# A change to a kernel

A Trainium2 kernel in raw Bass. Each change is traced through the code before it is run; then its result is given, and at the end why.

## The inputs

From the reference program:

~~~python
kernel_name = 'mk_perceiver_d1_seqx_r8_17d38c'
~~~

The reference program's inputs, by name, type and shape:

~~~text
x: float32 [16, 64, 256]
ctx_1024: float32 [16, 1601, 128]
L0_xattn_Wq: float32 [256, 2048]
L0_xattn_Wk: float32 [128, 2048]
L0_xattn_Wv: float32 [128, 2048]
L0_xattn_Wo: float32 [2048, 256]
L0_xattn_gq: float32 [128]
L0_xattn_gk: float32 [128]
L0_attn_W_qkv: float32 [256, 768]
L0_attn_W_out: float32 [256, 256]
L0_attn_b_out: float32 [256]
L0_ffn_W_gate: float32 [16, 256]
L0_ffn_W_qkv: float32 [768, 256]
~~~

## The kernel

This version passes the check below. Parts that the changes do not touch are left out, as marked.

~~~python
from collections import namedtuple
from contextlib import ExitStack
import concourse.bass as bass
import numpy as np
from concourse import mybir
from concourse.alu_op_type import AluOpType as ALU
F32 = mybir.dt.float32
F32R = mybir.dt.float32r
BF16 = mybir.dt.bfloat16
I32 = mybir.dt.int32
ACT = mybir.ActivationFunctionType
AX = mybir.AxisListType
ABSMAX = bass.bass_isa.ReduceOp.absmax
B, SQ, DIM = 16, 64, 256
SKV, CD = 1601, 128
H, D = 16, 128
INNER = H * D
HS, DS = 16, 16
P = 128
WC = DIM // P
NPAIR = B // 2
HQ = H * SQ
NT = -(-SKV // P)
ROWS = -(-SKV // NT)
FULL = SKV // NT
REST = SKV - FULL * NT
TP = 2 * NT
BANK = 512
# ... lines 29 to 33 left out
EPS = 1e-5
# ... lines 35 to 38 left out
CREDIT = 64
# ... lines 40 to 52 left out
def at(i, per, k):
    return per * i + (CREDIT + k)
class Shared:
    pass
def semaphores(nc, ctx, tag, names):
    return namedtuple(tag, names)(*(ctx.enter_context(nc.semaphore(f"{tag}_{n}")) for n in names.split()))
def alone(eng, sem):
    eng.sem_inc(sem, 1)
def over(ap, n):
    return ap.unsqueeze(len(ap.shape)).broadcast_to([*ap.shape, n])
def inverse_root_start(nc, dve, sem, x, total, n):
    nc.vector.tensor_scalar(x, total, 1.0 / n, EPS, ALU.mult, ALU.add).then_inc(sem, 1)
def inverse_root_guess(nc, act, S, i, log, y, x):
    act.wait_ge(S.x, at(i, 1, 1))
    nc.scalar.activation(log, x, ACT.Ln).then_inc(S.log, 1)
    act.wait_ge(S.log, at(i, 1, 1))
    nc.scalar.activation(y, log, ACT.Exp, scale=-0.5).then_inc(S.guess, 1)
def inverse_root_end(nc, dve, S, i, y, u, x, out):
    dve.wait_ge(S.guess, at(i, 1, 1))
    nc.vector.scalar_tensor_tensor(u, y, -0.5, y, ALU.mult, ALU.mult).then_inc(S.newton, 1)
    dve.wait_ge(S.newton, at(i, 2, 1))
    nc.vector.tensor_tensor(u, u, x, ALU.mult).then_inc(S.newton, 1)
    dve.wait_ge(S.newton, at(i, 2, 2))
    nc.vector.scalar_tensor_tensor(out, u, 1.5, y, ALU.add, ALU.mult).then_inc(S.root, 1)
ROOT = "x log guess newton root"
def primed(nc, ctx, plain, *loops):
    zero, made = semaphores(nc, ctx, *plain), [semaphores(nc, ctx, *group) for group in loops]
    sems = [(sem, 0) for sem in zero] + [(sem, CREDIT) for group in made for sem in group]
    def prime(eng, first):
        for sem, value in sems[first::5]:
            eng.sem_clear(sem)
            if value:
                eng.sem_inc(sem, value)
    with nc.Block() as block:
        @block.sync
        def _(sp):
            prime(sp, 0)
        @block.scalar
        def _(act):
            prime(act, 1)
        @block.vector
        def _(dve):
            prime(dve, 2)
        @block.gpsimd
        def _(pool):
            prime(pool, 3)
        @block.tensor
        def _(pe):
            prime(pe, 4)
    return (zero, *made)
def context_of(T):
    return T.raw[0:ROWS, :].rearrange("p (b t c) -> p b t c", b=2, c=CD)
def load_context(nc, sp, T, dram, i, b, sems):
    raw, rows = context_of(T), dram["ctx_1024"]
    one = rows[bass.ds(2 * i + b, 1)] if not isinstance(i, int) else rows[2 * i + b:2 * i + b + 1]
    sp.dma_start(raw[0:FULL, b, :, :], one[:, 0:FULL * NT, :].rearrange("n (p t) c -> p (n t) c", t=NT)).then_inc(sems[0], 16)
    sp.dma_start(raw[FULL:ROWS, b, 0:REST, :], one[:, FULL * NT:SKV, :]).then_inc(sems[1], 16)
PREP_SEMS = ("x gains wk wq0 wq1 wq2 wq3 consts gprod gmax made stats moments centred lnT lnTh lnTl wkT wkTh wkTl wqh wql "
             "wkh wkl zeroed context")
Q_SLOTS = 3
X_SLOTS = 2 * BANK // DIM
ITEM_SEMS = "q square qgh qgl total log y half newton root qw out"
def queries(nc, T, psum, dram):
    psT, psK, psS, psO, psM = psum
# ... lines 117 to 123 stand in the diff
        stats, mv = sb("stats", [P, NPAIR, 6]), sb("mv", [P, NPAIR, 2])
        lx = sb("lx", [P, 5, NPAIR])
        xTh, xTl = sb("xTh", [P, WC, NPAIR * P], F32R), sb("xTl", [P, WC, NPAIR * P], F32R)
        square, log, half = sb("square", [P, 2, BANK]), sb("log", [P, BANK]), sb("half", [P, BANK])
        y, scaled, root = sb("y", [P, 2, BANK]), sb("scaled", [P, BANK]), sb("root", [P, BANK])
        qgh, qgl = sb("qgh", [P, Q_SLOTS, BANK], F32R), sb("qgl", [P, Q_SLOTS, BANK], F32R)
        S, L = primed(nc, ctx, ("query", PREP_SEMS + " " + ITEM_SEMS), ("queryln", ROOT))
        wq_there = (S.wq0, S.wq1, S.wq2, S.wq3)
        items = [(h, g) for h in range(H) for g in range(GROUPS)]
        turned = [(psK, 0), (psK, 1), (psS, 0), (psS, 1)]
        block = ctx.enter_context(nc.Block())
# ... lines 135 to 137 left out
        def quad(q):
            return slice(q * BANK, (q + 1) * BANK)
        def wq(q):
            size = WC * BANK
# ... lines 142 to 149 left out
        def _(sp):
            sp.dma_start(T.xs[:, :, :], dram["x"].rearrange("b q c -> (b q) c").rearrange("(n p) c -> p n c", p=P)).then_inc(S.x, 16)
            for q, sem in enumerate(wq_there):
                sp.dma_start(wq(q), dram["L0_xattn_Wq"].rearrange("(k p) n -> p k n", p=P)[:, :, quad(q)]).then_inc(sem, 16)
                if q == 0:
                    sp.dma_start(g2[:, 0:1], dram["L0_xattn_gq"].rearrange("(p a) -> p a", a=1)).then_inc(S.gains, 16)
                    sp.dma_start(g2[:, 1:2], dram["L0_xattn_gk"].rearrange("(p a) -> p a", a=1)).then_inc(S.gains, 16)
# ... lines 157 to 161 left out
        @block.gpsimd
        def _(pool):
            nc.gpsimd.memset(T.ident[:, :], 0.0).then_inc(S.consts, 1)
            pool.wait_ge(S.consts, 1)
            nc.gpsimd.affine_select(out=T.ident[:, :], in_=T.ident[:, :], compare_op=ALU.not_equal, fill=1.0,
# ... lines 167 to 173 stand in the diff
                if q == 0:
                    pool.wait_ge(S.gprod, 1)
                    nc.gpsimd.partition_all_reduce(gmax[:, 0:1], T.gcol[:, 0:1], P, ABSMAX).then_inc(S.gmax, 1)
            pool.wait_ge(S.wkh, 1)
            nc.gpsimd.tensor_tensor(T.wkl[:, :], wk, T.wkh[:, :].bitcast(F32), ALU.subtract).then_inc(S.wkl, 1)
# ... lines 179 to 181 left out
        def _(pe):
            pe.wait_ge(S.consts, 3)
# ... lines 184 to 204 left out
            def step(n, m, o):
                if n is not None:
# ... lines 207 to 212 left out
                    for k in range(WC):
                        for w, x in ((wqh, xTh), (wql, xTh), (wqh, xTl)):
                            last = nc.tensor.matmul(psK[:, n % 2, :], w[:, k, h * P:(h + 1) * P], x[:, k, g * BANK:(g + 1) * BANK],
# ... lines 216 to 218 left out
                if m is not None:
                    pe.wait_ge(S.square, m + 1)
                    if m >= 2:
                        pe.wait_ge(S.newton, m - 1)
                    nc.tensor.matmul(psS[:, m % 2, :], T.ones[:, :], square[:, m % 2, :], start=True, stop=True).then_inc(S.total, 1)
# ... lines 224 to 233 left out
        def _(act):
            nc.scalar.preload_act_table_set(LN_EXP)
            def wq_high(q):
                act.wait_ge(wq_there[q], 16)
                nc.scalar.activation(wqh[:, :, quad(q)], wq(q), ACT.Copy).then_inc(S.wqh, 1)
            inverse_root_guess(nc, act, L, 0, lx[:, 1, :], lx[:, 2, :], lx[:, 0, :])
            def wk_high(q):
                act.wait_ge(S.wkT, q + 1)
                nc.scalar.activation(wkTh[:, HB * q:HB * (q + 1), :], psO[:, q % 2, :].rearrange("p (h c) -> p h c", c=CD),
                                     ACT.Copy).then_inc(S.wkTh, 1)
# ... lines 244 to 246 left out
            for j in range(NPAIR // PW):
                bank, slot = turned[j]
                act.wait_ge(S.lnT, PW * (j + 1))
                nc.scalar.activation(xTh[:, :, j * PW * P:(j + 1) * PW * P], bank[:, slot, :].rearrange("p (k n) -> p k n", k=WC), ACT.Copy).then_inc(S.lnTh, 1)
# ... lines 251 to 254 left out
            nc.scalar.activation(T.wkh[:, :], wk, ACT.Copy).then_inc(S.wkh, 1)
            act.wait_ge(S.consts, 5)
            act.wait_ge(S.made, 1)
            def step(n, m, o):
                if n is not None:
# ... lines 260 to 262 left out
                    nc.scalar.activation(square[:, n % 2, :], psK[:, n % 2, :], ACT.Square).then_inc(S.square, 1)
                if o is not None:
                    act.wait_ge(S.log, o + 1)
                    if o >= 2:
                        act.wait_ge(S.root, o - 1)
                    nc.scalar.activation(y[:, o % 2, :], log[:, :], ACT.Exp, scale=-0.5).then_inc(S.y, 1)
                if n is not None:
                    if n >= Q_SLOTS:
                        act.wait_ge(S.qw, n - Q_SLOTS + 1)
                    nc.scalar.activation(qgh[:, n % Q_SLOTS, :], psK[:, n % 2, :], ACT.Copy, scale=T.gcol[:, 1:2]).then_inc(S.qgh, 1)
                if o is not None:
                    act.wait_ge(S.y, o + 1)
                    if o:
                        act.wait_ge(S.newton, o)
# ... lines 277 to 283 stand in the diff
            dve.wait_ge(S.x, 16)
            for i in range(NPAIR):
                nc.vector.bn_stats(stats[:, i, :], T.xs[:, i, :]).then_inc(S.stats, 1)
            for i in range(NPAIR):
                dve.wait_ge(S.stats, i + 1)
                nc.vector.bn_aggr(mv[:, i, :], stats[:, i, :]).then_inc(S.moments, 1)
            dve.wait_ge(S.moments, NPAIR)
            inverse_root_start(nc, dve, L.x, lx[:, 0, :], mv[:, :, 1:2].rearrange("p n a -> p (n a)"), 1)
            inverse_root_end(nc, dve, L, 0, lx[:, 2, :], lx[:, 3, :], lx[:, 0, :], lx[:, 4, :])
            dve.wait_ge(L.root, at(0, 1, 1))
            for i in range(NPAIR):
                if i >= X_SLOTS:
                    dve.wait_ge(S.lnT, i - X_SLOTS + 1)
                nc.vector.tensor_scalar(xn_of(i), T.xs[:, i, :], mv[:, i, 0:1], lx[:, 4, i:i + 1],
                                        ALU.subtract, ALU.mult).then_inc(S.centred, 1)
            def wk_low(q):
                dve.wait_ge(S.wkTh, q + 1)
                nc.vector.tensor_tensor(wkTl[:, HB * q:HB * (q + 1), :], psO[:, q % 2, :].rearrange("p (h c) -> p h c", c=CD),
                                        wkTh[:, HB * q:HB * (q + 1), :].bitcast(F32), ALU.subtract).then_inc(S.wkTl, 1)
            for q in range(2):
                wk_low(q)
            for j in range(NPAIR // PW):
# ... lines 306 to 308 left out
                nc.vector.tensor_tensor(xTl[:, :, cols], bank[:, slot, :].rearrange("p (k n) -> p k n", k=WC),
                                        xTh[:, :, cols].bitcast(F32), ALU.subtract).then_inc(S.lnTl, 1)
# ... lines 311 to 313 left out
            nc.vector.tensor_tensor(T.gcol[:, 0:1], g2[:, 0:1], g2[:, 1:2], ALU.mult).then_inc(S.gprod, 1)
            dve.wait_ge(S.gprod, 1)
            nc.vector.tensor_scalar(T.gcol[:, 1:2], T.gcol[:, 0:1], float(SCALE), None, ALU.mult).then_inc(S.made, 1)
            dve.wait_ge(S.made, 1)
            nc.vector.tensor_copy(T.identb[:, :], T.ident[:, :]).then_inc(S.made, 1)
            def step(n, m, o):
                if o is not None:
                    dve.wait_ge(S.half, o + 1)
                    if o:
                        dve.wait_ge(S.root, o)
                    nc.vector.scalar_tensor_tensor(scaled[:, :], psS[:, o % 2, :], float(D * EPS), half[:, :], ALU.add, ALU.mult).then_inc(S.newton, 1)
                if n is not None:
                    dve.wait_ge(S.qgh, n + 1)
                    nc.vector.scalar_tensor_tensor(qgl[:, n % Q_SLOTS, :], psK[:, n % 2, :], T.gcol[:, 1:2], qgh[:, n % Q_SLOTS, :].bitcast(F32),
                                                   ALU.mult, ALU.subtract).then_inc(S.qgl, 1)
                if o is not None:
                    dve.wait_ge(S.newton, o + 1)
                    nc.vector.scalar_tensor_tensor(root[:, :], scaled[:, :], 1.5, y[:, o % 2, :], ALU.subtract, ALU.mult).then_inc(S.root, 1)
                    dve.wait_ge(S.root, o + 1)
                    dve.wait_ge(S.qw, o + 1)
                    if o == GROUPS - 1:
                        dve.wait_ge(S.wkl, 1)
                    nc.vector.scalar_tensor_tensor(out(o), psO[:, o % 2, :].rearrange("p (m q) -> p m q", q=SQ), -1.0,
                                                   root[:, :].rearrange("p (m q) -> p m q", q=SQ), ALU.mult, ALU.mult).then_inc(S.out, 1)
            steps(step)
            dve.wait_ge(S.gmax, 1)
# ... lines 340 to 346 stand in the diff
        def sb(name, shape, dt=F32):
            return ctx.enter_context(nc.sbuf_tensor(f"c_{name}", shape, dt))
        raw = context_of(T)
        ch, cl = sb("ch", [ROWS, 2, NT, CD], F32R), sb("cl", [ROWS, 2, NT, CD], F32R)
# ... lines 351 to 362 stand in the diff
            return at(i, per * TP, per * t + (per if k is None else k))
        def batch_done(i, batch, per=1, k=None):
# ... lines 365 to 373 stand in the diff
            for t in range(LAG, TP if last else TP + LAG):
                yield tuple(u if not last or u < TP else None for u in (t, t + 2, t + 3, t + 4, t + 5))
        def pipeline(eng, emit, end=None, begin=None):
            for t in range(-5, LAG):
                emit(0, *(u if u >= 0 else None for u in (t, t + 2, t + 3, t + 4, t + 5)))
# ... lines 379 to 388 left out
        def out_half(i, batch, half):
            pair, b = i + batch // 2, batch % 2
            big = T.big[:, :].rearrange("p (n b m) -> p n b m", b=2, m=HQ)
            n = slice(pair, pair + 1) if isinstance(pair, int) else bass.ds(pair, 1)
            return big[:, n, b, half * BANK:(half + 1) * BANK].rearrange("p n m -> p (n m)")
        @block.sync
        def _(sp):
# ... lines 396 to 398 left out
            with sp.Fori(0, NPAIR - 1) as i:
                for b in range(2):
                    sp.wait_ge(S.ct, done(i, NT * (b + 1) - 1, 1))
                    alone(sp, W.passed)
                    sp.wait_ge(S.nat, batch_done(i, b, len(PIECES)))
                    load_context(nc, sp, T, dram, i + 1, b, loaded[b])
            sp.wait_ge(S.ct, done(NPAIR - 1, TP - 1, 1))
            sp.wait_ge(S.nat, batch_done(NPAIR - 1, 1, len(PIECES)))
            sp.dma_start(T.raw[:, 0:INNER], dram["L0_xattn_Wv"]).then_inc(W.wv, 16)
            sp.dma_start(T.raw[:, INNER:INNER + HB * DIM].rearrange("p (h n) -> p h n", n=DIM),
                         dram["L0_xattn_Wo"].rearrange("(h p) n -> p h n", p=P)[:, 0:HB, :]).then_inc(W.wo, 16)
            sp.wait_ge(W.wv, 16)
            sp.wait_ge(W.wo, 16)
        @block.tensor
        def _(pe):
            def key_chunk(i, k, c):
                slot = CT_SLOT[k % TP]
                if c == 0:
                    pe.wait_ge(S.ctl, done(i, k, 1))
                pe.wait_ge(S.ksq, done(i, k, KC, c - 1))
                cols = slice(c * BANK, (c + 1) * BANK)
                for n, (x, w) in enumerate(((cTh, T.wkh), (cTh, T.wkl), (cTl, T.wkh))):
                    last = nc.tensor.matmul(psK[0:ROWS, c % 2, :], x[:, slot, :], w[:, cols], start=(n == 0), stop=(n == 2))
                last.then_inc(S.kmm, 1)
            def score_half(i, s, half):
                slot, b = CT_SLOT[s % TP], s % TP // NT
                if s % NT == 0 and half == 0:
                    pe.wait_ge(S.qh, batch_done(i, s // NT, 2))
                    pe.wait_ge(S.ql, batch_done(i, s // NT, 2))
                pe.wait_ge(S.zz, done(i, s, 2, half - 1))
                cols = slice(half * BANK, (half + 1) * BANK)
                for n, (x, w) in enumerate(((cTh, qwh), (cTh, qwl), (cTl, qwh))):
                    last = nc.tensor.matmul(psS[0:ROWS, half, :], x[:, slot, :], w[:, b, cols], start=(n == 0), stop=(n == 2))
                last.then_inc(S.smm, 1)
            def weigh_half(i, v, half):
                batch, b, tile, rows = v // NT, v % TP // NT, v % NT, rows_of(v)
                if half == 0:
                    pe.wait_ge(S.pl, done(i, v, 1))
                    if tile == 0:
                        pe.wait_ge(S.nat, batch_done(i, batch, len(PIECES)))
                        pe.wait_ge(S.oev_a, batch_done(i, batch - 1))
                        pe.wait_ge(S.oev_d, batch_done(i, batch - 1))
                cols = slice(half * BANK, (half + 1) * BANK)
                for n, (x, w) in enumerate(((ch, ph), (ch, pl), (cl, ph))):
                    last = nc.tensor.matmul(psO[:, half, :], x[0:rows, b, tile, :], w[0:rows, v % 2, cols],
# ... lines 444 to 455 stand in the diff
                    if x % NT == 0:
                        pair, b = x // TP, x % TP // NT
# ... lines 458 to 463 stand in the diff
                    key_chunk(i, k, 0)
                if s is not None:
                    score_half(i, s, 0)
                if k is not None:
# ... lines 468 to 472 left out
                if v is not None:
                    weigh_half(i, v, 0)
                if k is not None:
                    key_chunk(i, k, 3)
# ... lines 477 to 489 stand in the diff
            nc.scalar.preload_act_table_set(LN_EXP)
            def square(i, k, c):
                act.wait_ge(S.kmm, done(i, k, KC, c + 1))
                act.wait_ge(S.ksum, done(i, k - 2, 2, c // 2 + 1))
# ... lines 494 to 500 stand in the diff
                nc.scalar.activation(ph[:, s % 2, :], prob[:, s % 2, :], ACT.Copy).then_inc(S.phi, 1)
            def query_high(i, batch, half):
                b = batch % 2
                heads = slice(half * H // 2, (half + 1) * H // 2)
                act.wait_ge(S.smm, done(i, NT * (batch - 1) - 1, 2))
                pair = i + batch // 2
                src = T.queries[:, bass.ds(pair, 1), b, heads, :] if not isinstance(pair, int) else T.queries[:, pair:pair + 1, b, heads, :]
                nc.scalar.activation(qwh[:, b, half * BANK:(half + 1) * BANK], src.rearrange("p n h q -> p (n h q)"), ACT.Copy).then_inc(S.qh, 1)
            def context_high(i, batch, piece):
                b = batch % 2
                if piece == 0:
                    for k2 in range(2):
                        act.wait_ge(loaded[b][k2], 16 * i + 16 * (batch // 2 + 1))
# ... lines 514 to 535 stand in the diff
                if v is not None and v % NT == NT - 1:
                    evacuate(i, v // NT)
                if v is not None:
                    batch, n = v // NT, v % NT
                    if batch and n in (0, 4):
                        logarithms(i, batch - 1, n // 4)
                    if batch and n in (1, 5):
                        inverses(i, batch - 1, n // 4)
                    if n in (6, 7) and more(i, batch + 1):
                        query_high(i, batch + 1, n - 6)
# ... lines 546 to 561 stand in the diff
                alone(act, W.passed)
                dst = out_half(i, batch, 0)
                nc.scalar.activation(dst, psO[:, 0, :], ACT.Copy).then_inc(S.oev_a, 1)
            def begin(n):
                if n in (0, 1):
# ... lines 567 to 571 left out
        def _(dve):
            def context_low(i, batch, piece):
                b = batch % 2
                dve.wait_ge(S.nath, batch_done(i, batch, len(PIECES), piece + 1))
                nc.vector.tensor_tensor(cl[:, b, PIECES[piece], :], raw[:, b, PIECES[piece], :],
                                        ch[:, b, PIECES[piece], :].bitcast(F32), ALU.subtract).then_inc(S.nat, 1)
            def query_low(i, batch, half):
                b = batch % 2
                heads, cols = slice(half * H // 2, (half + 1) * H // 2), slice(half * BANK, (half + 1) * BANK)
                dve.wait_ge(S.qh, batch_done(i, batch, 2, half + 1))
                dve.wait_ge(S.smm, done(i, NT * (batch - 1) - 1, 2))
                pair = i + batch // 2
                src = T.queries[:, bass.ds(pair, 1), b, heads, :] if not isinstance(pair, int) else T.queries[:, pair:pair + 1, b, heads, :]
                nc.vector.tensor_tensor(qwl[:, b, cols], src.rearrange("p n h q -> p (n h q)"), qwh[:, b, cols].bitcast(F32),
# ... lines 586 to 595 stand in the diff
                    dve.wait_ge(R.root, done(i, s, 1))
                    dve.wait_ge(S.acc, done(i, s - 2, 1))
# ... lines 598 to 604 stand in the diff
                nc.vector.tensor_copy(out_half(i, batch, 1), psO[:, 1, :]).then_inc(S.oev_d, 1)
# ... lines 606 to 613 stand in the diff
                    key_sums(i, k, 0)
                if x is not None:
                    dve.wait_ge(S.cth, done(i, x, 1))
                    dve.wait_ge(S.smm, done(i, x - ct_before(x), 2))
                    nc.vector.tensor_tensor(cTl[:, CT_SLOT[x % TP], :], psT[:, 0:ROWS], cTh[:, CT_SLOT[x % TP], :].bitcast(F32),
                                            ALU.subtract).then_inc(S.ctl, 1)
# ... lines 620 to 627 stand in the diff
                    evacuate(i, v // NT)
                if v is not None:
                    batch, n = v // NT, v % NT
                    if batch and n in (2, 6):
                        newton_start(i, batch - 1, n // 4)
# ... lines 633 to 639 left out
                newton_start(i, batch, half)
                newton_end(i, batch, half)
            def probs_low(i, s):
                dve.wait_ge(S.phi, done(i, s, 1))
                dve.wait_ge(S.vmm, done(i, s - 2, 1))
# ... lines 645 to 651 stand in the diff
                nc.vector.scalar_tensor_tensor(den[:, 3, :], den[:, 2, :], 2.0, den[:, 1, :], ALU.add, ALU.mult).then_inc(S.dfull, 1)
            def begin(n):
                if n in (0, 1):
                    query_low(0, 0, n)
                if n:
# ... lines 657 to 659 left out
        def _(pool):
            def step(i, v, s, r, k, x):
                if s is not None and s > 0:
                    low_and_sum(i, s - 1)
                elif s is None and v == TP - 2:
                    low_and_sum(i, TP - 1)
                if v is not None and v % NT in (4, 8) and v >= NT:
                    normalise(i, v // NT - 1, v % NT // 8)
            def normalise(i, batch, half):
                pool.wait_ge(S.dfull, batch_done(i, batch, 2, half + 1))
                pool.wait_ge((S.oev_a, S.oev_d)[half], batch_done(i, batch))
                out = out_half(i, batch, half)
                nc.gpsimd.tensor_tensor(out, out, den[:, 3, :], ALU.mult).then_inc(S.norm, 1)
            def low_and_sum(i, s):
                batch, rows = s // NT, rows_of(s)
                pool.wait_ge(S.phi, done(i, s, 1))
                if not at_end(i, s):
                    pool.wait_ge(S.vmm, done(i, s - 2, 1))
                    nc.gpsimd.tensor_tensor(pl[:, s % 2, :], prob[:, s % 2, :], ph[:, s % 2, :].bitcast(F32), ALU.subtract).then_inc(S.pl, 1)
                if s % NT == 0:
                    pool.wait_ge(S.den, batch_done(i, batch - 2, 2))
                    nc.gpsimd.tensor_tensor(acc[:, batch % 2, :], prob[:, s % 2, :], T.zero[0:ROWS, :].broadcast_to([ROWS, HQ]), ALU.add).then_inc(S.acc, 1)
                else:
                    pool.wait_ge(S.acc, done(i, s - 1, 1))
                    nc.gpsimd.tensor_tensor(acc[0:rows, batch % 2, :], acc[0:rows, batch % 2, :], prob[0:rows, s % 2, :], ALU.add).then_inc(S.acc, 1)
            pipeline(pool, step, normalise)
HEAD_SEMS = ("wo_next wo_rest wqkv vT vTh vTl woh wol wvo wvoh wvol oh ol out outT back x2 high low passed")
OUT_SEMS = "stats moments centred lnT lnTh lnTl qkvmm qkv_a qkv_b amax"
QUADS = H // HB
O_SLOTS = 4
def project(nc, T, psum, dram):
    psT, psK, psS, psO, psM = psum
    with ExitStack() as ctx:
        def sb(name, shape, dt=F32):
            return ctx.enter_context(nc.sbuf_tensor(f"o_{name}", shape, dt))
# ... lines 695 to 703 left out
        W, S, L = primed(nc, ctx, ("heads", HEAD_SEMS), ("out", OUT_SEMS), ("outln", ROOT))
        flat = T.qkv[:, :, :].rearrange("p n m -> p (n m)")
        wv = T.raw[:, 0:INNER].rearrange("p (h d) -> p h d", d=D)
# ... lines 707 to 741 left out
        def _(sp):
            wo = dram["L0_xattn_Wo"].rearrange("(h p) n -> p h n", p=P)
# ... lines 744 to 925 left out
def scores_pe(nc, pe, S, scores, qT, kbd, start=True):
# ... lines 927 to 963 left out
def self_attentions(nc, T, psum, dram):
    psT, psK, psS, psO, psM = psum
    with ExitStack() as ctx:
        def sb(name, shape, dt=F32):
            return ctx.enter_context(nc.sbuf_tensor(f"s_{name}", shape, dt))
# ... lines 969 to 978 left out
        prob, pT = sb("prob", [P, HS * SQ]), sb("pT", [P, HS // 2, P])
# ... lines 980 to 989 left out
        W, A, AS, G, GS, L = primed(nc, ctx, ("ws", "wout bout wgate wqkv gT gTe wT wTe m8 m2 sel causal maskb iota iotaf xb selb am amall sc stored passed"),
                                    ("att", ATT_SEMS), ("attsm", SM_SEMS), ("ffn", FFN_SEMS), ("ffnsm", SM_SEMS), ("ffnln", ROOT))
# ... lines 992 to 1182 left out
        def _(dve):
# ... lines 1184 to 1206 left out
            def step(a, f, g, z):
# ... lines 1208 to 1246 left out
                if f is not None:
                    dve.wait_ge(G.dup, at(f, 1, 1))
                    nc.vector.tensor_tensor(vbd2[:, :, 0:2 * DS].rearrange("p b (h d) -> p b h d", d=DS),
                                            ffn_dup.rearrange("p (b d) -> p b d", b=2).unsqueeze(2).broadcast_to([P, 2, 2, DS]),
                                            mask2[:, :].unsqueeze(1).unsqueeze(3).broadcast_to([P, 2, 2, DS]), ALU.mult).then_inc(GS.vbd, 1)
                if z is not None:
                    quantise(z)
                if a is not None:
                    pv, inv = values_and_inverse_dve(nc, dve, AS, a, att_pv, st)
                    nc.vector.scalar_tensor_tensor(o[:, :].rearrange("p (m h d) -> p m h d", h=2, d=DS), pv, sc[:, 1, 2:3], inv,
                                                   ALU.mult, ALU.mult).then_inc(A.o, 1)
                if f is not None:
                    softmax_dve(nc, dve, GS, f, ffn_scores.rearrange("p a n -> p (a n)"), prob2[:, :], st2)
                if a is not None:
# ... lines 1261 to 1263 left out
                    nc.vector.tensor_tensor(latents(a), att_proj, latents(a), ALU.add).then_inc(A.x3, 1)
                if a is not None:
                    dve.wait_ge(A.x3, at(a, 1, 1))
            def quantise(z):
# ... lines 1268 to 1270 left out
                nc.vector.tensor_scalar(e[:, :], e[:, :], 2.0 ** -6, 1.5 * 2.0 ** 20, ALU.max, ALU.mult).then_inc(A.magic, 1)
                dve.wait_ge(A.magic, at(z, 1, 1))
                nc.vector.tensor_tensor(u[:, :], u[:, :], e[:, :], ALU.add).then_inc(A.sum, 1)
                dve.wait_ge(A.sum, at(z, 1, 1))
                nc.vector.tensor_tensor(r8[:, :], u[:, :], e[:, :], ALU.subtract).then_inc(A.q8, 1)
            def block_diagonal(a, c):
                k8 = bf[:, (NC + c) * P:(NC + c + 1) * P].rearrange("p (b k) -> p b k", b=2).unsqueeze(2).broadcast_to([P, 2, HH, SQ])
                m8 = mask8[:, :].unsqueeze(1).unsqueeze(3).broadcast_to([P, 2, HH, SQ])
                nc.vector.tensor_tensor(k8bd[:, c, :, :, :], k8, m8, ALU.mult).then_inc(A.kbd, 1)
            def select_head(f):
                dve.wait_ge(G.mm, at(f, 3, 1))
                nc.vector.tensor_reduce(gs[:, 0:1], ffn_gate, AX.X, ALU.max).then_inc(G.gmax, 1)
                dve.wait_ge(G.gmax, at(f, 1, 1))
                nc.vector.tensor_scalar(gt[:, 3, :], ffn_gate, gs[:, 0:1], None, ALU.subtract).then_inc(G.gsub, 1)
                nc.vector.tensor_scalar(gt[:, 0, :], ffn_gate, gs[:, 0:1], None, ALU.is_ge).then_inc(G.eq, 1)
                dve.wait_ge(G.eq, at(f, 1, 1))
                nc.vector.tensor_tensor(gt[:, 1, :], gt[:, 0, :], iota[:, :], ALU.mult).then_inc(G.cand, 1)
# ... lines 1288 to 1292 left out
                nc.vector.tensor_reduce(gs[:, 2:3], gt[:, 4, :], AX.X, ALU.add).then_inc(G.gsum, 1)
                dve.wait_ge(G.gsum, at(f, 1, 1))
                nc.vector.reciprocal(gs[:, 3:4], gs[:, 2:3]).then_inc(G.gtop, 1)
            def selected(f):
                dve.wait_ge(G.ind, at(f, 1, 1))
                dve.wait_ge(G.q, at(f, 1, 1))
                nc.vector.tensor_tensor(kw[:, :].rearrange("p (h d) -> p h d", d=DS), psK[:, 0, DIM:2 * DIM].rearrange("p (h d) -> p h d", d=DS),
                                        over(gt[:, 2, :], DS), ALU.mult).then_inc(G.kw, 1)
                dve.wait_ge(G.mm, at(f, 3, 3))
                nc.vector.tensor_tensor(vw[:, :].rearrange("p (h d) -> p h d", d=DS), psK[:, 1, 0:DIM].rearrange("p (h d) -> p h d", d=DS),
                                        over(gt[:, 2, :], DS), ALU.mult).then_inc(G.vw, 1)
                dve.wait_ge(G.kw, at(f, 1, 1))
                nc.vector.tensor_reduce(ks[:, 0, :], kw[:, :].rearrange("p (h d) -> p d h", d=DS), AX.X, ALU.add).then_inc(G.ks, 1)
                dve.wait_ge(G.vw, at(f, 1, 1))
                nc.vector.tensor_reduce(ks[:, 1, :], vw[:, :].rearrange("p (h d) -> p d h", d=DS), AX.X, ALU.add).then_inc(G.vs, 1)
# ... lines 1308 to 1311 left out
                nc.vector.tensor_scalar(ks[:, 2, :], ks[:, 1, :], gs[:, 3:4], None, ALU.mult).then_inc(G.vtop, 1)
            pipeline(dve, step)
def build(nc, dram):
    with ExitStack() as ctx:
        def sb(name, shape, dt=F32):
            return ctx.enter_context(nc.sbuf_tensor(name, shape, dt))
        def pb(name, banks):
            return ctx.enter_context(nc.psum_tensor(name, [P, banks, BANK] if banks > 1 else [P, BANK], F32))
# ... lines 1320 to 1326 stand in the diff
            T.queries = T.big[:, :].rearrange("p (n b h q) -> p n b h q", n=NPAIR, b=2, q=SQ)
            T.raw = crossing.enter_context(nc.sbuf_tensor("raw", [P, 2 * NT * CD], F32))
            with ExitStack() as keys:
                T.wkh = keys.enter_context(nc.sbuf_tensor("wkh", [P, INNER], F32R))
                T.wkl = keys.enter_context(nc.sbuf_tensor("wkl", [P, INNER], F32R))
# ... lines 1332 to 1338 left out
def kernel(**inputs):
# ... lines 1340 to 1343 left out
    for name in _INS:
        a = np.ascontiguousarray(inputs[name])
        arrays[f"in_{name}"] = a
        dram[name] = nc.dram_tensor(f"in_{name}", a.shape, mybir.dt.from_np(a.dtype), kind="ExternalInput").ap()
    dram["out"] = nc.dram_tensor("out", (B, SQ, DIM), F32, kind="ExternalOutput").ap()
# ... lines 1349 to 1351 left out
~~~

## The check

Each version is built for the chip and then run in the instruction-level simulator with its race detector on. The run must end, and the outputs must be finite and agree with the reference within bounds. A version can fail by a data race, a semaphore race, a deadlock, NaN or inf, wrong values, a read of memory that it has not written, or a refusal by the build. The simulator fills memory that was never written with NaN and refuses most reads of bytes that still belong to an earlier tile.

## Change 1, to the kernel above

~~~diff
--- before.py
+++ after.py
@@ -117,7 +117,7 @@
     with ExitStack() as ctx:
         def sb(name, shape, dt=F32):
             return ctx.enter_context(nc.sbuf_tensor(f"q_{name}", shape, dt))
-        g2, gmax, eps = sb("g2", [P, 2]), sb("gmax", [P, 2]), sb("eps", [P, 1])
+        g2, gmax = sb("g2", [P, 2]), sb("gmax", [P, 2])
         wk, wq_last = T.queries[:, NPAIR - 1, :, :, :].rearrange("p b h q -> p (b h q)"), sb("wq", [P, WC, BANK])
         wqh, wql = sb("wqh", [P, WC, INNER], F32R), sb("wql", [P, WC, INNER], F32R)
         wkTh, wkTl = sb("wkTh", [P, H, CD], F32R), sb("wkTl", [P, H, CD], F32R)
@@ -167,7 +167,7 @@
                                     base=0, pattern=[[-1, P]], channel_multiplier=1).then_inc(S.consts, 1)
             nc.gpsimd.memset(T.ones[:, :], 1.0).then_inc(S.consts, 1)
             nc.gpsimd.memset(T.zero[:, :], 0.0).then_inc(S.consts, 1)
-            nc.gpsimd.memset(eps[:, :], EPS).then_inc(S.consts, 1)
+            nc.gpsimd.memset(T.eps[:, :], EPS).then_inc(S.consts, 1)
             for q in range(KC):
                 pool.wait_ge(S.wqh, q + 1)
                 nc.gpsimd.tensor_tensor(wql[:, :, quad(q)], wq(q), wqh[:, :, quad(q)].bitcast(F32), ALU.subtract).then_inc(S.wql, 1)
@@ -277,7 +277,7 @@
                     nc.scalar.activation(half[:, :], y[:, o % 2, :], ACT.Square, scale=float(np.sqrt(0.5 / D))).then_inc(S.half, 1)
                 if m is not None:
                     act.wait_ge(S.total, m + 1)
-                    nc.scalar.activation(log[:, :], psS[:, m % 2, :], ACT.Ln, scale=1.0 / D, bias=eps[:, :]).then_inc(S.log, 1)
+                    nc.scalar.activation(log[:, :], psS[:, m % 2, :], ACT.Ln, scale=1.0 / D, bias=T.eps[:, :]).then_inc(S.log, 1)
             steps(step)
         @block.vector
         def _(dve):
@@ -340,7 +340,8 @@
             nc.vector.tensor_scalar(gmax[:, 1:2], gmax[:, 0:1], -float(np.sqrt(D)), LIMIT, ALU.mult, ALU.add).then_inc(S.made, 1)
             dve.wait_ge(S.made, 3)
             nc.vector.tensor_scalar(T.shift[:, :], gmax[:, 1:2], 0.0, None, ALU.min).then_inc(S.made, 1)
-MAIN_SEMS = "ct cth ctl kmm ksq ksum smm zz expd phi pl acc vmm nath nat qh ql oev_a oev_d den dlog dinv dneg dfull norm"
+MAIN_SEMS = "ct cth ctl kmm ksq ksum smm zz expd phi pl acc vmm nath nat qh ql oev_a oev_d den dcopy dlog dinv dneg dfull norm"
+KEY_SEMS = "log guess half newton root"
 def cross_attention(nc, T, psum, dram):
     psT, psK, psS, psO, psM = psum
     with ExitStack() as ctx:
@@ -351,12 +352,12 @@
         cTh, cTl = sb("cTh", [CD, CT_SLOTS, ROWS], F32R), sb("cTl", [CD, CT_SLOTS, ROWS], F32R)
         qwh, qwl = sb("qwh", [CD, 2, HQ], F32R), sb("qwl", [CD, 2, HQ], F32R)
         sq = sb("sq", [ROWS, 2, INNER])
-        ss = sb("ss", [ROWS, 2, 6, H])
+        ss, lg = sb("ss", [ROWS, 2, H]), sb("lg", [ROWS, 2, 3, H])
         prob = sb("prob", [ROWS, 2, HQ])
         ph, pl = sb("ph", [ROWS, 2, HQ], F32R), sb("pl", [ROWS, 2, HQ], F32R)
         acc = sb("acc", [ROWS, 2, HQ])
         den = sb("den", [P, 4, BANK])
-        W, S, R = primed(nc, ctx, ("wc", "wv wo loaded00 loaded01 loaded10 loaded11 passed"), ("main", MAIN_SEMS), ("keyrms", ROOT))
+        W, S, R = primed(nc, ctx, ("wc", "wv wo loaded00 loaded01 loaded10 loaded11 passed"), ("main", MAIN_SEMS), ("keyrms", KEY_SEMS))
         loaded = ((W.loaded00, W.loaded01), (W.loaded10, W.loaded11))
         block = ctx.enter_context(nc.Block())
         def done(i, t, per, k=None):
@@ -365,9 +366,7 @@
             return at(i, 2 * per, per * batch + (per if k is None else k))
         def more(i, batch):
             return batch < 2 or not isinstance(i, int) or i < NPAIR - 1
-        psM_all, psT_all = psM[:, :], psT[:, :]
-        def den_bank(i, batch, half):
-            return psT_all if isinstance(i, int) and (i, batch, half) == (NPAIR - 1, 1, 1) else psM_all
+        key_half_square, key_product = psM[0:ROWS, 0:H], psM[0:ROWS, H:2 * H]
         def at_end(i, s):
             return isinstance(i, int) and i == NPAIR - 1 and s >= TP - 2
         def steps(i, last):
@@ -444,12 +443,12 @@
                                             start=(tile == 0 and n == 0), stop=(tile == NT - 1 and n == 2))
                 if half:
                     last.then_inc(S.vmm, 1)
-            def denominators(i, batch, half):
+            def denominators(i, batch, half, x):
                 if half == 0:
                     pe.wait_ge(S.acc, done(i, NT * (batch + 1) - 1, 1))
-                if den_bank(i, batch, half) is psM_all:
-                    pe.wait_ge(S.dneg, batch_done(i, batch, 2, half))
-                nc.tensor.matmul(den_bank(i, batch, half), T.ones[0:ROWS, :], acc[:, batch % 2, half * BANK:(half + 1) * BANK],
+                pe.wait_ge(S.ctl, done(i, x, 1))
+                pe.wait_ge(S.dcopy, batch_done(i, batch, 2, half))
+                nc.tensor.matmul(psT[:, :], T.ones[0:ROWS, :], acc[:, batch % 2, half * BANK:(half + 1) * BANK],
                                  start=True, stop=True).then_inc(S.den, 1)
             def step(i, v, s, r, k, x):
                 if x is not None:
@@ -458,6 +457,9 @@
                         for k2 in range(2):
                             pe.wait_ge(loaded[b][k2], 16 * i + 16 * (pair + 1))
                     pe.wait_ge(S.ctl, done(i, x - 1, 1))
+                    if v is not None and v >= NT and (v - 1) % NT in (NT - 1, 3):
+                        after = (v - 1) % NT == 3
+                        pe.wait_ge(S.dcopy, batch_done(i, (v - 1) // NT - after, 2, after + 1))
                     nc.tensor.transpose(psT[:, 0:ROWS], raw[:, x % TP // NT, x % NT, :],
                                         T.ident[0:ROWS, 0:ROWS]).then_inc(S.ct, 1)
                 if k is not None:
@@ -477,13 +479,14 @@
                 if v is not None:
                     weigh_half(i, v, 1)
                 if v is not None:
+                    newest = x if x is not None else TP - 1
                     if v % NT == NT - 1:
-                        denominators(i, v // NT, 0)
+                        denominators(i, v // NT, 0, newest)
                     elif v % NT == 3 and v > NT:
-                        denominators(i, v // NT - 1, 1)
+                        denominators(i, v // NT - 1, 1, newest)
             def end(i, batch, half):
                 if half:
-                    denominators(i, batch, half)
+                    denominators(i, batch, half, TP - 1)
             pipeline(pe, step, end)
         @block.scalar
         def _(act):
@@ -494,7 +497,18 @@
                 nc.scalar.activation(sq[:, k % 2, c * BANK:(c + 1) * BANK], psK[0:ROWS, c % 2, :], ACT.Square).then_inc(S.ksq, 1)
             def exponentials(i, s):
                 act.wait_ge(S.zz, done(i, s, 2))
-                nc.scalar.activation(prob[:, s % 2, :], prob[:, s % 2, :], ACT.Exp, bias=T.shift[0:ROWS, :]).then_inc(S.expd, 1)
+                nc.scalar.activation(prob[:, s % 2, :], prob[:, s % 2, :], ACT.Exp, bias=T.shift[0:ROWS, :], scale=-1.0).then_inc(S.expd, 1)
+            def key_log(i, r):
+                act.wait_ge(S.ksum, done(i, r, 2))
+                nc.scalar.activation(lg[:, r % 2, 0, :], ss[:, r % 2, :], ACT.Ln, scale=1.0 / D, bias=T.eps[0:ROWS, :]).then_inc(R.log, 1)
+            def key_guess(i, r):
+                act.wait_ge(R.log, done(i, r, 1))
+                act.wait_ge(R.root, done(i, r - 2, 1))
+                nc.scalar.activation(lg[:, r % 2, 1, :], lg[:, r % 2, 0, :], ACT.Exp, scale=-0.5).then_inc(R.guess, 1)
+            def key_half(i, r):
+                act.wait_ge(R.guess, done(i, r, 1))
+                act.wait_ge(R.root, done(i, r - 1, 1))
+                nc.scalar.activation(key_half_square, lg[:, r % 2, 1, :], ACT.Square, scale=float(np.sqrt(0.5 / D))).then_inc(R.half, 1)
             def probs_high(i, s):
                 act.wait_ge(S.expd, done(i, s, 1))
                 act.wait_ge(S.vmm, done(i, s - 2, 1))
@@ -514,22 +528,27 @@
                     act.wait_ge(S.vmm, done(i, NT * (batch - 1) - 1, 1))
                 nc.scalar.activation(ch[:, b, PIECES[piece], :], raw[:, b, PIECES[piece], :], ACT.Copy).then_inc(S.nath, 1)
             def step(i, v, s, r, k, x):
+                if v is not None and v >= NT and v % NT in (0, 4):
+                    totals(i, v // NT - 1, v % NT // 4)
                 e = s - 1 if s is not None and s > 0 else TP - 1 if s is None and v == TP - 2 else None
                 if e is not None:
                     exponentials(i, e)
                 if k is not None:
                     square(i, k, 0)
+                if r is not None:
+                    key_log(i, r)
                 if e is not None:
                     probs_high(i, e)
+                if r is not None:
+                    key_guess(i, r)
                 if k is not None:
                     square(i, k, 1)
+                if r is not None:
+                    key_half(i, r)
                 if x is not None:
                     act.wait_ge(S.ct, done(i, x, 1))
                     act.wait_ge(S.smm, done(i, x - ct_before(x), 2))
                     nc.scalar.activation(cTh[:, CT_SLOT[x % TP], :], psT[:, 0:ROWS], ACT.Copy).then_inc(S.cth, 1)
-                if r is not None:
-                    n = at(i, TP, r) - CREDIT
-                    inverse_root_guess(nc, act, R, n, ss[:, r % 2, 2, :], ss[:, r % 2, 3, :], ss[:, r % 2, 1, :])
                 if k is not None:
                     square(i, k, 2)
                     square(i, k, 3)
@@ -546,16 +565,21 @@
                     if n in CONTEXT_HIGH and more(i, batch + 1):
                         context_high(i, batch + 1, CONTEXT_HIGH.index(n))
             def end(i, batch, half):
+                totals(i, batch, half)
                 logarithms(i, batch, half)
                 inverses(i, batch, half)
+            def totals(i, batch, half):
+                act.wait_ge(S.den, batch_done(i, batch, 2, half + 1))
+                act.wait_ge(S.dneg, batch_done(i, batch, 2, half))
+                nc.scalar.activation(den[:, 0, :], psT[:, :], ACT.Copy).then_inc(S.dcopy, 1)
             def logarithms(i, batch, half):
-                act.wait_ge(S.den, batch_done(i, batch, 2, half + 1))
-                act.wait_ge(S.dinv, batch_done(i, batch, 2, half))
-                nc.scalar.activation(den[:, 0, :], den_bank(i, batch, half), ACT.Ln).then_inc(S.dlog, 1)
+                act.wait_ge(S.dcopy, batch_done(i, batch, 2, half + 1))
+                act.wait_ge(S.dfull, batch_done(i, batch, 2, half))
+                nc.scalar.activation(den[:, 2, :], den[:, 0, :], ACT.Ln).then_inc(S.dlog, 1)
             def inverses(i, batch, half):
                 act.wait_ge(S.dlog, batch_done(i, batch, 2, half + 1))
                 act.wait_ge(S.dfull, batch_done(i, batch, 2, half))
-                nc.scalar.activation(den[:, 1, :], den[:, 0, :], ACT.Exp, scale=-1.0).then_inc(S.dinv, 1)
+                nc.scalar.activation(den[:, 1, :], den[:, 2, :], ACT.Exp, scale=-1.0).then_inc(S.dinv, 1)
             def evacuate(i, batch):
                 act.wait_ge(S.vmm, done(i, NT * (batch + 1) - 1, 1))
                 act.wait_ge(S.ql, batch_done(i, batch, 2))
@@ -586,10 +610,18 @@
                                         ALU.subtract).then_inc(S.ql, 1)
             def key_sums(i, k, part):
                 dve.wait_ge(S.ksq, done(i, k, KC, 2 * part + 2))
-                dve.wait_ge(R.x, done(i, k - 2, 1))
-                nc.vector.tensor_reduce(ss[:, k % 2, 0, 8 * part:8 * part + 8],
+                dve.wait_ge(R.log, done(i, k - 2, 1))
+                dve.wait_ge(R.newton, done(i, k - 2, 1))
+                nc.vector.tensor_reduce(ss[:, k % 2, 8 * part:8 * part + 8],
                                         sq[:, k % 2, part * 2 * BANK:(part + 1) * 2 * BANK].rearrange("p (h d) -> p h d", d=D),
                                         AX.X, ALU.add).then_inc(S.ksum, 1)
+            def key_root(i, r):
+                dve.wait_ge(S.ksum, done(i, r, 2))
+                dve.wait_ge(R.half, done(i, r, 1))
+                nc.vector.scalar_tensor_tensor(key_product, ss[:, r % 2, :], float(D * EPS), key_half_square, ALU.add, ALU.mult).then_inc(R.newton, 1)
+                dve.wait_ge(R.newton, done(i, r, 1))
+                dve.wait_ge(S.zz, done(i, r - 2, 2))
+                nc.vector.scalar_tensor_tensor(lg[:, r % 2, 2, :], key_product, 1.5, lg[:, r % 2, 1, :], ALU.subtract, ALU.mult).then_inc(R.root, 1)
             def scale_scores(i, s, half):
                 cols = slice(half * BANK, (half + 1) * BANK)
                 if half == 0:
@@ -598,7 +630,7 @@
                 dve.wait_ge(S.smm, done(i, s, 2, half + 1))
                 nc.vector.tensor_tensor(prob[:, s % 2, cols].rearrange("p (h q) -> p h q", q=SQ),
                                         psS[0:ROWS, half, :].rearrange("p (h q) -> p h q", q=SQ),
-                                        over(ss[:, s % 2, 5, 8 * half:8 * half + 8], SQ), ALU.mult).then_inc(S.zz, 1)
+                                        over(lg[:, s % 2, 2, 8 * half:8 * half + 8], SQ), ALU.mult).then_inc(S.zz, 1)
             def evacuate(i, batch):
                 dve.wait_ge(S.vmm, done(i, NT * (batch + 1) - 1, 1))
                 alone(dve, W.passed)
@@ -606,8 +638,6 @@
             def step(i, v, s, r, k, x):
                 if r is not None:
                     key_sums(i, r, 1)
-                    dve.wait_ge(S.ksum, done(i, r, 2))
-                    inverse_root_start(nc, dve, R.x, ss[:, r % 2, 1, :], ss[:, r % 2, 0, :], D)
                 if s is not None:
                     scale_scores(i, s, 0)
                 if k is not None:
@@ -620,8 +650,7 @@
                 if s is not None:
                     scale_scores(i, s, 1)
                 if r is not None:
-                    n = at(i, TP, r) - CREDIT
-                    inverse_root_end(nc, dve, R, n, ss[:, r % 2, 3, :], ss[:, r % 2, 4, :], ss[:, r % 2, 1, :], ss[:, r % 2, 5, :])
+                    key_root(i, r)
                 if v is not None and at_end(i, v + 1) and v + 1 < TP:
                     probs_low(i, v + 1)
                 if v is not None and v % NT == NT - 1:
@@ -645,7 +674,7 @@
                 nc.vector.tensor_tensor(pl[:, s % 2, :], prob[:, s % 2, :], ph[:, s % 2, :].bitcast(F32), ALU.subtract).then_inc(S.pl, 1)
             def newton_start(i, batch, half):
                 dve.wait_ge(S.dinv, batch_done(i, batch, 2, half + 1))
-                nc.vector.scalar_tensor_tensor(den[:, 2, :], den_bank(i, batch, half), -1.0, den[:, 1, :], ALU.mult, ALU.mult).then_inc(S.dneg, 1)
+                nc.vector.scalar_tensor_tensor(den[:, 2, :], den[:, 0, :], -1.0, den[:, 1, :], ALU.mult, ALU.mult).then_inc(S.dneg, 1)
             def newton_end(i, batch, half):
                 dve.wait_ge(S.dneg, batch_done(i, batch, 2, half + 1))
                 dve.wait_ge(S.norm, batch_done(i, batch, 2, half))
@@ -1320,7 +1349,7 @@
         psum = pb("psT", 1), pb("psK", 2), pb("psS", 2), pb("psO", 2), pb("psM", 1)
         T = Shared()
         T.ident, T.identb = sb("ident", [P, P]), sb("identb", [P, P], BF16)
-        T.ones, T.zero, T.shift, T.gcol = sb("ones", [P, P]), sb("zero", [P, 1]), sb("shift", [P, 1]), sb("gcol", [P, 2])
+        T.ones, T.zero, T.eps, T.shift, T.gcol = sb("ones", [P, P]), sb("zero", [P, 1]), sb("eps", [P, 1]), sb("shift", [P, 1]), sb("gcol", [P, 2])
         T.xs, T.amax = sb("xs", [P, NPAIR, DIM]), sb("amax", [P, NPAIR, 3])
         with ExitStack() as crossing:
             T.big = crossing.enter_context(nc.sbuf_tensor("big", [P, NPAIR * 2 * HQ], F32))
~~~

### Trace

1. Hunks in order.
- `queries`: local `eps` becomes `T.eps`, allocated in `build`, memset under `S.consts`, read as Ln bias.
- Semaphores: `dcopy` joins `MAIN_SEMS`; `keyrms` uses `KEY_SEMS` (`x` removed, `half` added).
- `ss` becomes [ROWS, 2, H]; new `lg` is [ROWS, 2, 3, H].
- `den_bank` is removed; `key_half_square` is `psM[0:ROWS, 0:16]`, `key_product` is `psM[0:ROWS, 16:32]`.
- PE: `denominators` writes `psT[:, :]` behind `S.ctl` and `S.dcopy`; the transpose gains a conditional `S.dcopy` wait.
- ACT: Exp gains `scale=-1.0`; new `key_log`, `key_guess`, `key_half`, `totals`; `logarithms` and `inverses` move slots of `den`.
- DVE: `key_sums` waits change; new `key_root`; `scale_scores` reads `lg[:, s % 2, 2, ...]`; `newton_start` reads `den[:, 0, :]`.

2. Constants. NT = 13, ROWS = 124, TP = 26, and a step is (v, s, r, k, x) = (t, t+2, t+3, t+4, t+5). `done(i, t, 1)` = 64 + 26i + t + 1. `batch_done(i, batch, 2, k)` = 64 + 4i + 2·batch + k. `LAG` and the body of `pipeline` are left out; `steps` runs t from LAG to TP+LAG−1, so every i covers 26 consecutive values of v.

3. `T.eps`. Its memset is the fifth `S.consts` increment and `act.wait_ge(S.consts, 5)` precedes the query steps. The bias in `key_log` is read on ACT in a later block, after that same wait. The tile now outlives `queries`.

4. Values of the key root. log = Ln(ss/D + eps), y = exp(−log/2), half = y²·0.5/D, product = (ss + D·eps)·half = 0.5·x·y². Then (product − 1.5)·y is minus the Newton root. Scores times that are negated, and `scale=-1.0` restores the sign before the bias is added, as the Trainium skill, "ScalarE: Activation LUTs", gives func(scale·in + bias).

5. Operands. The first op of `key_root` takes `ss` from SBUF and `key_half_square` from PSUM; the second takes `key_product` from PSUM and `lg` from SBUF. Each has one PSUM tensor input, and both PSUM writes are fp32, which the Trainium skill, "PSUM — Partial Sum Buffer", allows. No GPSIMD op touches PSUM.

6. Can ACT and DVE meet in bank `psM`? `key_half(r)` waits `R.root` for r−1, the last DVE access of the previous tile. `key_root(r)` waits `R.half` for r, its second op `R.newton` for r. For i = 0, r = 0 `key_half` needs 64, met by credit; r = 1 needs 65, posted by `key_root(0)`. `R.newton` is now one increment a tile, matching `done(i, r, 1)`. The bank is strictly alternated, and PE no longer writes it.

7. `ss` and `lg` reuse.
- `ss` slot k%2: readers of tile k−2 are `key_log` and the first op of `key_root`, both waited in `key_sums`.
- `lg[.., 0]`: `key_log(r)` overwrites what `key_guess(r−2)` read; the earlier `key_half(r−2)` waited on `R.guess` for r−2.
- `lg[.., 1]`: `key_guess(r)` waits `R.root` r−2, which itself follows `R.half` r−2.
- `lg[.., 2]`: written after `S.zz` for r−2, read after `R.root` for s in the retained wait of `scale_scores`.

8. Denominator matmul into `psT`. At step t it waits `S.ctl` for x = t+5, and that DVE op waited `S.cth`, so both readers of the transpose are complete. In the tail x is None and TP−1 = 25 is the last transpose. The `S.dcopy` wait for (0, 0, 0) is 64, for (0, 0, 1) is 65, posted by `totals(0, 0, 0)` at v = 13.

9. Next transpose against the `totals` read. Denominators fall at v = 12, 16, 25, 29; `totals` at v = 13, 17, 26, 30. The guard fires at v = 13 (65), v = 17 (batch 1−1 = 0, k = 2, 66), v = 26 (67), v = 30 (68), each the count of the matching `totals`. For v = 4 in the prologue `v >= NT` is false on both engines. Coverage of v = 30 in the loop needs LAG ≥ 5; the passing code's `logarithms` at n = 4 with `batch` true has the identical requirement on `S.den` counts, so the new counts agree with the old ones wherever v falls.

10. ACT read of the transpose after `totals`: `cTh` copy waits `S.ct`, posted after the guard. This transpose never accumulates, and the matmul has `start=True`.

11. Deadlock at v = 13? ACT begins with `totals`, needing `S.den` from the end of PE step 12. That needs `S.ctl` for x = 17 (DVE step 12, needing ACT step 12), `S.acc` for tile 12 (Pool step 11), and `weigh_half(12)`. It also needs `S.dneg` 64. All lie in earlier steps. At v = 17 `S.dneg` 65 comes from DVE v = 15.

12. Deadlock within a step? `key_log(r)` needs `key_sums(r, 1)`, first in DVE step t, which needs squares 2, 3 of ACT step t−1, `R.log` and `R.newton` for r−2. `key_half(r)` needs `key_root(r−1)` from DVE step t−1, which needs `key_half(r−1)`. DVE's `cTl` op needs `S.cth` later in ACT step t, after `key_half(r)`, which needs nothing from DVE beyond the start of step t. `key_sums(k, 0)` waits `R.newton` for k−2 = r−1, issued in step t−1. No cycle forms.

13. `den` slots, numbering each (batch, half) as j = 0, 1, ...
- Slot 0: `totals(j)` waits `S.dneg` 64+j, so `newton_start(j−1)` is done; that followed `S.dinv`, which followed `S.dlog`, covering the Ln read too.
- Slot 2: `logarithms(j)` waits `S.dfull` 64+j, covering the read by `newton_end(j−1)`. `newton_start(j)` overwrites it after `S.dinv` j, the completion of the Exp that read it. Its read of slot 0 follows `dcopy`, `dlog`, `dinv`.
- Slot 1: written after `S.dfull` 64+j, as before.
- `logarithms` at v = 17 needs `newton_end(0)`; its position in the DVE step is left out. It follows `newton_start` at v = 15 and precedes `normalise` at v = 17 on Pool. If it sits at v = 16 nothing blocks; at v = 17 it would follow the `cTl` op, but `logarithms` comes last in ACT's step, after `S.cth`, so either order resolves.

14. Tail, i = 7. `denominators(1, 0)` at v = 25 waits `S.dcopy` 64+28+2, from v = 17. `end(1, 0)` on ACT copies, then PE's `end(1, 1)` waits for 95. ACT `totals(1, 1)` needs `S.den` 96 and `S.dneg` 95, from `newton_start` in DVE's `end(1, 0)`, which waits only on ACT's `end(1, 0)`. The chain completes.

15. Space. `ss` shrinks from 768 B to 128 B, `lg` adds 384 B; one `eps` row moves to the outer scope. `Square` and `Copy` already run under `LN_EXP` in `queries`. Semaphore count rises by one.

16. Weighing. No fault was found. The riskiest new access is the transpose into `psT` after the denominator copy, closed by `pe.wait_ge(S.dcopy, batch_done(i, (v - 1) // NT - after, 2, after + 1))`; next is the shared `psM` bank, closed by the `R.root` wait in `key_half`. The residual risk is a race in omitted lines. The forecast is a pass.

Verdict before the run: it passes the check (chance of passing: 80 in 100).

### Result

The version passed the check. It also gave the right result on a Trainium2 chip.

## Why change 1 passed

A near version failed with a data race:

~~~text
PsumBankConflict: PSUM bank conflict (core 0): DVE WRITE(psT) and the earlier Activation READ(psT) both use PSUM bank 0, partitions 0-31, and nothing orders them: the earlier instruction is Activation instruction #180 and engine DVE is only synchronized with Activation instructions through #179.
Prior Instruction I-3949 : ACT Activation wait:S[main_smm]>=60 out=[dt.float32r@c_cTh_set+124:[[620, 128], [1, 124]]] in=[dt.float32@psT_set:[[512, 128], [1, 124]], 0, 1, 0] func=ActivationFunctionType.Copy  update:S[main_cth]++1
[cut]
~~~

From that version to this one (the hunks that bear on the fault; 6 others are left out):

~~~diff
--- before.py
+++ after.py
@@ -353,5 +353,5 @@
         qwh, qwl = sb("qwh", [CD, 2, HQ], F32R), sb("qwl", [CD, 2, HQ], F32R)
         sq = sb("sq", [ROWS, 2, INNER])
-        lg = sb("lg", [ROWS, 2, 4, H])
+        ss, lg = sb("ss", [ROWS, 2, H]), sb("lg", [ROWS, 2, 3, H])
         prob = sb("prob", [ROWS, 2, HQ])
         ph, pl = sb("ph", [ROWS, 2, HQ], F32R), sb("pl", [ROWS, 2, HQ], F32R)
@@ -367,11 +367,5 @@
         def more(i, batch):
             return batch < 2 or not isinstance(i, int) or i < NPAIR - 1
-        psM_all, psT_all = psM[:, :], psT[:, :]
-        def key_total(k):
-            return psT[0:ROWS, P + 2 * H * (k % 2):P + 2 * H * (k % 2) + H]
-        def key_product(k):
-            return psT[0:ROWS, P + 2 * H * (k % 2) + H:P + 2 * H * (k % 2) + 2 * H]
-        def den_bank(i, batch, half):
-            return psT_all if isinstance(i, int) and (i, batch, half) == (NPAIR - 1, 1, 1) else psM_all
+        key_half_square, key_product = psM[0:ROWS, 0:H], psM[0:ROWS, H:2 * H]
         def at_end(i, s):
             return isinstance(i, int) and i == NPAIR - 1 and s >= TP - 2
@@ -450,10 +444,10 @@
                 if half:
                     last.then_inc(S.vmm, 1)
-            def denominators(i, batch, half):
+            def denominators(i, batch, half, x):
                 if half == 0:
                     pe.wait_ge(S.acc, done(i, NT * (batch + 1) - 1, 1))
-                if den_bank(i, batch, half) is psM_all:
-                    pe.wait_ge(S.dneg, batch_done(i, batch, 2, half))
-                nc.tensor.matmul(den_bank(i, batch, half), T.ones[0:ROWS, :], acc[:, batch % 2, half * BANK:(half + 1) * BANK],
+                pe.wait_ge(S.ctl, done(i, x, 1))
+                pe.wait_ge(S.dcopy, batch_done(i, batch, 2, half))
+                nc.tensor.matmul(psT[:, :], T.ones[0:ROWS, :], acc[:, batch % 2, half * BANK:(half + 1) * BANK],
                                  start=True, stop=True).then_inc(S.den, 1)
             def step(i, v, s, r, k, x):
@@ -464,4 +458,7 @@
                             pe.wait_ge(loaded[b][k2], 16 * i + 16 * (pair + 1))
                     pe.wait_ge(S.ctl, done(i, x - 1, 1))
+                    if v is not None and v >= NT and (v - 1) % NT in (NT - 1, 3):
+                        after = (v - 1) % NT == 3
+                        pe.wait_ge(S.dcopy, batch_done(i, (v - 1) // NT - after, 2, after + 1))
                     nc.tensor.transpose(psT[:, 0:ROWS], raw[:, x % TP // NT, x % NT, :],
                                         T.ident[0:ROWS, 0:ROWS]).then_inc(S.ct, 1)
@@ -503,5 +501,5 @@
             def key_log(i, r):
                 act.wait_ge(S.ksum, done(i, r, 2))
-                nc.scalar.activation(lg[:, r % 2, 0, :], key_total(r), ACT.Ln, scale=1.0 / D, bias=T.eps[0:ROWS, :]).then_inc(R.log, 1)
+                nc.scalar.activation(lg[:, r % 2, 0, :], ss[:, r % 2, :], ACT.Ln, scale=1.0 / D, bias=T.eps[0:ROWS, :]).then_inc(R.log, 1)
             def key_guess(i, r):
                 act.wait_ge(R.log, done(i, r, 1))
@@ -510,6 +508,6 @@
             def key_half(i, r):
                 act.wait_ge(R.guess, done(i, r, 1))
-                act.wait_ge(R.newton, done(i, r - 2, 1))
-                nc.scalar.activation(lg[:, r % 2, 2, :], lg[:, r % 2, 1, :], ACT.Square, scale=float(np.sqrt(0.5 / D))).then_inc(R.half, 1)
+                act.wait_ge(R.root, done(i, r - 1, 1))
+                nc.scalar.activation(key_half_square, lg[:, r % 2, 1, :], ACT.Square, scale=float(np.sqrt(0.5 / D))).then_inc(R.half, 1)
             def probs_high(i, s):
                 act.wait_ge(S.expd, done(i, s, 1))
@@ -608,5 +613,5 @@
                 dve.wait_ge(R.log, done(i, k - 2, 1))
                 dve.wait_ge(R.newton, done(i, k - 2, 1))
-                nc.vector.tensor_reduce(key_total(k)[:, 8 * part:8 * part + 8],
+                nc.vector.tensor_reduce(ss[:, k % 2, 8 * part:8 * part + 8],
                                         sq[:, k % 2, part * 2 * BANK:(part + 1) * 2 * BANK].rearrange("p (h d) -> p h d", d=D),
                                         AX.X, ALU.add).then_inc(S.ksum, 1)
@@ -614,8 +619,8 @@
                 dve.wait_ge(S.ksum, done(i, r, 2))
                 dve.wait_ge(R.half, done(i, r, 1))
-                nc.vector.scalar_tensor_tensor(key_product(r), key_total(r), float(D * EPS), lg[:, r % 2, 2, :], ALU.add, ALU.mult).then_inc(R.newton, 1)
+                nc.vector.scalar_tensor_tensor(key_product, ss[:, r % 2, :], float(D * EPS), key_half_square, ALU.add, ALU.mult).then_inc(R.newton, 1)
                 dve.wait_ge(R.newton, done(i, r, 1))
                 dve.wait_ge(S.zz, done(i, r - 2, 2))
-                nc.vector.scalar_tensor_tensor(lg[:, r % 2, 3, :], key_product(r), 1.5, lg[:, r % 2, 1, :], ALU.subtract, ALU.mult).then_inc(R.root, 1)
+                nc.vector.scalar_tensor_tensor(lg[:, r % 2, 2, :], key_product, 1.5, lg[:, r % 2, 1, :], ALU.subtract, ALU.mult).then_inc(R.root, 1)
             def scale_scores(i, s, half):
                 cols = slice(half * BANK, (half + 1) * BANK)
~~~

The change moves traffic between two PSUM banks, and the deciding rule is in the Trainium skill, "PSUM — Partial Sum Buffer": two engines in one bank and quadrant at once collide, even at different columns.

The near version placed `key_total` and `key_product` in `psT` from column 128 up, beside the transpose in columns 0 to 123. The message names the ACT copy into `cTh`, which posts `main_cth`, against a DVE write of `psT`. That write is likely the `tensor_reduce` in `key_sums`, which waits on `S.ksq`, `R.log` and `R.newton` but not on `S.cth`. The passing kernel has the same copy; there the key values sat in SBUF `ss` and DVE read the transpose only behind `dve.wait_ge(S.cth, done(i, x, 1))`.

This version reduces into `ss` and puts both PSUM scratch values in `psM`, where `act.wait_ge(R.root, done(i, r - 1, 1))` and `dve.wait_ge(R.half, done(i, r, 1))` make the two engines alternate. The denominators share `psT` behind `pe.wait_ge(S.ctl, done(i, x, 1))`, `act.wait_ge(S.den, batch_done(i, batch, 2, half + 1))` and the new `S.dcopy` wait before the transpose. This version without those waits was not run.

The trace in hindsight. Steps 6, 8 and 9 decided it, ordering every engine pair in `psM` and `psT`; the guard counts 65, 66, 67 and 68 recount correctly. Step 2 has a false clause, which did not affect the verdict: by `range(LAG, TP if last else TP + LAG)` a pass with `last` set stops at v = 25 and covers 26 − LAG values of v, so not every i covers 26. Step 2 also calls the body of `pipeline` left out, although its prologue loop is printed.

Step 9 rested on the left-out `LAG` and the unprinted rest of `pipeline` and closed by analogy with the passing code; step 13 rested on the unprinted position of `newton_end`, and step 14 on the unprinted order of the `end` calls. The completed run settles these, and step 16's doubt about a race in omitted lines, for the checker.

Step 16 ranked the transpose guard above the key scratch bank, whereas the near version's run failed on the placement of the key values; a missing guard was not run.

To carry over. When small scratch values move into PSUM, list every engine that touches the chosen bank and quadrant, not just the chosen columns, and find what orders each pair of engines; free columns beside a live transpose output in that bank and quadrant are not free to another engine without such an order.
